# A change to a kernel

A Trainium2 kernel in raw Bass. Each change is traced through the code before it is run; then its result is given, and at the end why.

## The inputs

From the reference program:

~~~python
kernel_name = 'mk_flamingo_gated_d2_seqx_r4_f7d096'
~~~

The reference program's inputs, by name, type and shape:

~~~text
x: float32 [1, 2048, 256]
ctx_2048: float32 [1, 1601, 512]
mask_BxS2_if0: int32 [1, 1601]
mask_BxS2_ik0: int32 [1, 1601]
g_xattn: float32 [2]
g_ffn: float32 [2]
L0_xattn_W_in: float32 [256, 256]
L0_xattn_b_in: float32 [256]
L0_xattn_g_res: float32 [256]
L0_xattn_g_init: float32 [512]
L0_ffn_router_w: float32 [256, 8]
L0_ffn_router_b: float32 [8]
L0_ffn_w1: float32 [8, 256, 2048]
L0_ffn_w2: float32 [8, 1024, 256]
L1_xattn_b: float32 [1]
L1_ffn_rw1: float32 [256, 1024]
L1_ffn_rb1: float32 [1024]
L1_ffn_rw2: float32 [1024, 8]
L1_ffn_rb2: float32 [8]
L1_ffn_w1: float32 [8, 256, 1024]
L1_ffn_b1: float32 [8, 1024]
L1_ffn_w2: float32 [8, 1024, 256]
L1_ffn_b2: float32 [8, 256]
~~~

## The kernel

This version passes the check below. Parts that the changes do not touch are left out, as marked.

~~~python
from contextlib import ExitStack
import numpy as np
import concourse.bass as bass
from concourse import mybir
F32 = mybir.dt.float32
F32R = mybir.dt.float32r
I32 = mybir.dt.int32
U32 = mybir.dt.uint32
BF16 = mybir.dt.bfloat16
ALU = mybir.AluOpType
ACT = mybir.ActivationFunctionType
AX = mybir.AxisListType
P = 128
D = 256
T = 2048
NC = T // P
S2 = 1601
NK = 13
REM = S2 - 12 * P
E = 8
FF = 1024
NT0 = T // P + E - 1
NT1 = 2 * T // P + E - 1
EPS = 1e-5
MASKED = -1e30
BEYOND = -3e38
C_ID, C_L, C_L2, C_U, C_ONE = 0, 128, 256, 384, 512
# ... lines 28 to 34 stand in the diff
    a = np.exp(-dt)
    j = np.arange(P)
    gap = (j[None, :] - j[:, None]).astype(np.float64)
    c[:, C_ID:C_ID + P] = np.eye(P)
    c[:, C_L:C_L + P] = np.where(gap >= 0, np.power(a, np.maximum(gap, 0)), 0.0)
    c[:, C_L2:C_L2 + P] = np.power(a, np.minimum(gap + P, 60.0))
# ... lines 41 to 54 left out
class Chain:
    def __init__(self, sem):
        self.sem, self.n = sem, 0
    def step(self, e, made):
        self.n += 1
        made.then_inc(self.sem, 1)
        e.wait_ge(self.sem, self.n)
def build(nc, cst, x, ctx_2048, plen, kmask, g_xattn, g_ffn, W_in, b_in, g_res, g_init, rw0, rb0, w01, w02,
          att_b, rw1, rb1, rw2, rb2, w11, w12, b12, out):
    es = ExitStack()
    with es:
        def sb(name, shape, dt=F32):
            return es.enter_context(nc.sbuf_tensor(name, shape, dt))[:, :]
        def sem(name):
            return es.enter_context(nc.semaphore(name))
        X = sb("X", [P, NC * D]).rearrange("p (c d) -> p c d", d=D)
        WS = [sb(f"WS{i}", [P, 6144]) for i in range(2)]
        KS = sb("KS", [P, E * NK * P], F32R).rearrange("p (h k) -> p h k", h=E)
        V = sb("V", [P, NK * D]).rearrange("p (c d) -> p c d", d=D)
        Z0 = sb("Z0", [P, 4096])
        Z1 = sb("Z1", [P, 4096])
        QS = [sb(f"QS{i}", [P, 2048], F32R).rearrange("p (h q) -> p h q", h=4) for i in range(2)]
        AK = [sb(f"AK{i}", [P, 1024], F32R).rearrange("p (h c) -> p h c", h=8) for i in range(2)]
        AU = [sb(f"AU{i}", [P, 512], F32R).rearrange("p (h c) -> p h c", h=4) for i in range(2)]
# ... lines 79 to 93 stand in the diff
            assert at[0] <= SMN, at[0]
            return SM[:, at[0] - n:at[0]]
        ident, ones = CT[:, C_ID:C_ID + P], CT[:, C_ONE:C_ONE + P]
        gates, tg, attb, gres = sm(4), sm(4), sm(1), sm(2)
        rw0s, rb0s, rb1s, rw2s, rb2s = sm(16), sm(8), sm(8), sm(64), sm(8)
        ssk, ssv, rs, mb = sm(NK), sm(NK), sm(NK), sm(NK)
        st6, mv, rst, rst2, nh = sm(NC * 6), sm(NC * 2), sm(NC), sm(NC), sm(16)
        flag = sm(4)
# ... lines 102 to 110 stand in the diff
        hoh = sm(NK * NC).rearrange("p (j c) -> p j c", c=NC)
        LOH = Z0[:, 2304:2304 + NK * P].rearrange("p (j q) -> p j q", q=P)
        iota128 = CT[:, C_I128:C_I128 + P]
        Win = Z0[:, 0:512].rearrange("p (k n) -> p k n", k=2)
# ... lines 115 to 121 stand in the diff
        XN, XT = HIN, HT
        FXL = [Z0[:, 256 * i:256 * i + 256] for i in range(2)]
        FXT = [Z0[:, 512 + 256 * i:768 + 256 * i] for i in range(2)]
# ... lines 125 to 131 stand in the diff
        MP = [Z0[:, 3328 + 16 * i:3344 + 16 * i] for i in range(2)]
        MX = Z0[:, 3360:3364]
        RT = Z0[:, 3368:3384]
        GR0 = [WS[1][:, 2048 + 256 * i:2304 + 256 * i] for i in range(NC)]
        PT = [Z1[:, 512 * i:512 * i + 512] for i in range(8)]
        PT += [WS[0][:, 2048 + 512 * i:2560 + 512 * i] for i in range(8)]
        ACC = [WS[i][:, 0:2048] for i in range(2)]
        PIECE = 402
        XR = [Z1[:, 256 * i:256 * i + 256] for i in range(4)]
        XG = [Z1[:, 1024 + 1024 * i:2048 + 1024 * i].rearrange("p (k q) -> p k q", k=2) for i in range(2)]
        HR = [Z1[:, 3072 + 512 * i:3584 + 512 * i] for i in range(2)]
        LT = Z0[0:8, 2048:2560]
# ... lines 144 to 168 stand in the diff
        a_silu, v_h, a_h = sem("a_silu"), sem("v_h"), sem("a_h")
        v_x2, v_qn, p_q, t_q, a_q, t_pc, v_pc, v_m, t_m, a_m = (
            sem(n) for n in ("v_x2", "v_qn", "p_q", "t_q", "a_q", "t_pc", "v_pc", "v_m", "t_m", "a_m"))
        t_s, a_p, p_acc, t_v, a_ot, a_rec, t_rec, v_rt, t_ot, v_ot, v_x3 = (
# ... lines 173 to 181 stand in the diff
        def val_done(n, kc, hh):
            before = 80 * n + 4 * kc + 4 * max(0, (kc - 1) // 2)
            return before + hh + (5 if kc and kc % 2 == 0 else 1)
# ... lines 185 to 217 left out
        def _(e):
            def turned(ring, key, ins, done):
# ... lines 220 to 222 left out
                if ring["free"].get(b):
                    e.wait_ge(*ring["free"][b])
# ... lines 225 to 270 left out
            for c in range(NC + 1):
                if c < NC:
                    e.wait_ge(v_xn, c + 1)
# ... lines 274 to 276 left out
                    e.transpose(PB[4 + c % 2][:, P:2 * P], XN[c % 4][:, P:2 * P], ident).then_inc(t_xn, 1)
# ... lines 278 to 284 left out
                             stop=True).then_inc(t_lg, 1)
            def ranks(l):
                n = E * NC * (1 + l)
# ... lines 288 to 294 stand in the diff
            e.matmul(PB[4][:, 0:1], CT[0:1, C_ONE:C_ONE + P], flag[0:1, 1:2], start=True, stop=True).then_inc(t_flag, 1)
            def experts(l, nt, ring, extra):
                up_n = 2 * FF if l == 0 else FF
                def turn_x(i):
                    e.wait_ge(d_xl[l][i % 2], landed(i, 2))
                    turned(ring, ("x", l, i), [FXL[i % 2][:, k * P:k * P + P] for k in range(2)],
                           (a_tr[l], ring["n"] + 1)).then_inc(t_tr[l], 1)
                    bank_of["xt", l, i] = ring["n"]
                def up(c):
                    i, n = divmod(c, 2)
                    w = WS[i % 2][:, 0:2 * up_n].rearrange("p (k n) -> p k n", k=2)
                    if n == 0:
                        e.wait_ge(a_tr[l], bank_of["xt", l, i])
                        e.wait_ge(d_up[l][i % 2], landed(i, 2))
# ... lines 309 to 320 left out
                def down(c):
# ... lines 322 to 325 left out
                    if n == 0:
                        e.wait_ge(d_down[l][i % 2], landed(i, 2))
                        if i >= 2:
                            e.wait_ge(v_y[l], i - 1)
# ... lines 330 to 343 left out
            def keys(c):
                if c % 2 == 0 and 1 <= c // 2 <= NK:
                    k = c // 2 - 1
                    e.wait_ge(v_ka, k + 1)
                    for f in range(2):
                        t = turned(ring0, ("k", k, f), [AK[k % 2][:, 4 * f + h, :].bitcast(F32) for h in range(4)],
                                   (a_tr[0], ring0["n"] + 1))
                        t.then_inc(t_tr[0], 1)
# ... lines 352 to 401 left out
            def values(n, kc):
# ... lines 403 to 407 left out
                for hh in range(4):
                    e.matmul(PB[6][32 * hh:32 * hh + 32, :], V[:, kc, (4 * hf + hh) * 32:(4 * hf + hh) * 32 + 32],
                             PT[(g + hh) % 16], start=kc == 0, stop=kc == NK - 1,
                             tile_position=(0, 32 * hh)).then_inc(t_v, 1)
# ... lines 412 to 434 left out
            for g in range(4):
                for t4 in range(4):
                    c = 4 * g + t4
                    e.wait_ge(v_xr, c + 1)
                    turned(ring, ("xr", c), [XR[c % 4][:, k * P:k * P + P] for k in range(2)],
                           (v_xg, c + 1)).then_inc(t_xr, 1)
                for f in range(9):
                    if f < 8:
# ... lines 443 to 445 left out
                        if m == 0:
                            e.wait_ge(d_rw1, 16)
# ... lines 448 to 460 left out
                    c = 4 * g + t4
                    t = e.transpose(PB[7][:, c * E:c * E + E], LT[:, t4 * P:t4 * P + P], ident[0:8, 0:8])
# ... lines 463 to 468 stand in the diff
        def _(e):
            def stats(c):
                vc.step(e, e.bn_stats(st6[:, 6 * c:6 * c + 6], X[:, c, :]))
                e.bn_aggr(mv[:, 2 * c:2 * c + 2], st6[:, 6 * c:6 * c + 6]).then_inc(vc.sem, 1)
                vc.n += 1
            def inv_std(a=0, b=NC):
                e.wait_ge(vc.sem, vc.n)
                e.tensor_scalar(rst[:, a:b], var[:, a:b], EPS, None, ALU.add).then_inc(v_pw, 1)
            e.memset(CK[:, 12, :], 0.0).then_inc(v_pad, 1)
            e.memset(V[:, 12, :], 0.0).then_inc(v_pad, 1)
# ... lines 479 to 495 left out
            e.tensor_tensor(LOH, lo.unsqueeze(2).broadcast_to([P, NK, P]),
                            iota128.unsqueeze(1).broadcast_to([P, NK, P]), ALU.is_equal).then_inc(v_loh, 1)
# ... lines 498 to 507 left out
            e.scalar_tensor_tensor(cn[:, 15:16], CT[:, C_LAST:C_LAST + 1], wrp[:, 2:3], cn[:, 15:16],
                                   ALU.mult, ALU.add).then_inc(v_cn, 1)
# ... lines 510 to 516 left out
            e.tensor_scalar(rs, rs, 1.0 / (2 * D), EPS, ALU.mult, ALU.add).then_inc(v_pw, 1)
            e.wait_ge(p_pw, 1)
            vc.step(e, e.tensor_scalar(rs, rs, float(np.float32(np.exp(-0.001))), None, ALU.mult))
            def evac_dep(c):
                e.wait_ge(t_dep, c + 1)
                if c >= 2:
                    e.wait_ge(d_dep[c % 2], landed(c - 2, 2))
                e.tensor_tensor(DR[c % 2], PB[6 + c % 2][:, 0:D], bIB, ALU.add).then_inc(v_dep, 1)
            e.wait_ge(d_small, 192)
            for c in range(NK):
                if c >= 3:
                    e.wait_ge(t_dep, c - 1)
                e.scalar_tensor_tensor(U3[c % 3], CK[:, c, :], rs[:, c:c + 1], gIB, ALU.mult, ALU.mult).then_inc(v_u, 1)
# ... lines 530 to 539 left out
            e.tensor_scalar(rst2, rst2, EPS, None, ALU.add).then_inc(v_pw, 1)
            e.wait_ge(p_pw, 3)
            vc.step(e, e.tensor_tensor(rst2, rst2, rst, ALU.mult))
            for k in range(2):
                e.tensor_scalar(Win[:, k, :], Win[:, k, :], gres[:, k:k + 1], None, ALU.mult).then_inc(v_win, 1)
            for c in range(NC + 2):
                if c < NC:
                    if c >= 4:
                        e.wait_ge(t_hin, c - 3)
                    e.tensor_scalar(HIN[c % 4], X[:, c, :], mean[:, c:c + 1], rst2[:, c:c + 1], ALU.subtract,
                                    ALU.mult).then_inc(v_hin, 1)
                b = c - 2
                if 0 <= b < NC:
                    e.wait_ge(t_h, b + 1)
                    e.wait_ge(d_dg[b % 4], landed(b, 4))
# ... lines 555 to 557 left out
                    e.scalar_tensor_tensor(X[:, b, :], DG[b % 4], tg[:, 0:1], X[:, b, :], ALU.mult,
                                           ALU.add).then_inc(v_x1, 1)
                    e.wait_ge(v_x1, b + 1)
                    stats(b)
            def route(l, rb, nt, logits):
                picks = 1 + l
                cc = NC * picks
# ... lines 565 to 577 left out
                if picks == 1:
                    e.tensor_tensor(a3, l3, m1.unsqueeze(2).broadcast_to([P, NC, E]), ALU.subtract).then_inc(v_la[l], 1)
                    e.wait_ge(a_ex[l], 1)
                    vc.step(e, e.tensor_reduce(pr[:, 0:NC], a3, AX.X, ALU.add))
                    vc.step(e, e.reciprocal(pr[:, 0:NC], pr[:, 0:NC]))
                else:
                    vc.step(e, e.scalar_tensor_tensor(l3, oh[:, 0:NC, :], -3.0e38, l3, ALU.mult, ALU.add))
                    pick(1, m2)
                    e.tensor_tensor(tt, m2, m1, ALU.subtract).then_inc(v_la[l], 1)
                    e.wait_ge(a_ex[l], 1)
# ... lines 588 to 590 left out
                e.tensor_scalar(pr[:, 0:cc], pr[:, 0:cc], tg[:, 2 + l:3 + l], None, ALU.mult).then_inc(v_oh[l], 1)
                e.wait_ge(t_rank[l], 1)
                seg = CT[:, C_SEG:C_SEG + n] if picks == 2 else CT[:, C_SEG16:C_SEG16 + n]
                vc.step(e, e.tensor_tensor_scan(inc[:, 0:n], seg, PB[5][:, 0:n], 0.0, ALU.mult, ALU.add))
                vc.step(e, e.tensor_tensor(rk[:, 0:n], inc[:, 0:n], PB[5][:, 0:n], ALU.subtract))
                vc.step(e, e.tensor_tensor(rk[:, 0:n], rk[:, 0:n], PB[4][:, 0:n], ALU.add))
# ... lines 597 to 631 stand in the diff
            vc.step(e, e.tensor_copy(MBH[:, 0:NK], mb))
            vc.step(e, e.tensor_tensor(MBH[:, NK:2 * NK], mb, MBH[:, 0:NK].bitcast(F32), ALU.subtract))
            vc.step(e, e.tensor_copy(ssk, mski))
            e.tensor_reduce(flag[:, 0:1], ssk, AX.X, ALU.max).then_inc(v_flag, 1)
            e.wait_ge(t_flag, 1)
            e.tensor_reduce(flag[0:1, 1:2], PB[4][0:1, 0:P], AX.X, ALU.max).then_inc(v_flag, 1)
            e.wait_ge(t_flag, 2)
            e.tensor_scalar(flag[:, 2:3], PB[4][:, 0:1], 32.0 ** -0.5, None, ALU.mult).then_inc(v_flag, 1)
            e.wait_ge(v_flag, 3)
            def experts(l, nt, extra):
                def gated(c):
                    h = FS[c % 4]
                    e.wait_ge(t_up[l], 2 * c + 2)
                    e.wait_ge(a_silu, c + 1)
                    e.tensor_tensor(h, h, PB[2 * (c % 2) + 1], ALU.mult).then_inc(v_h, 1)
                def out_row(i):
                    y = PB[6 + i % 2][:, 0:D]
                    e.wait_ge(t_down[l], 2 * i + 2)
# ... lines 650 to 659 stand in the diff
                    if c >= 2 and c % 2 == 0:
                        out_row((c - 2) // 2)
                    extra(c)
            def keys(c):
                if c % 2 == 1 and c // 2 < NK:
# ... lines 665 to 669 left out
                    if k >= 2:
                        e.wait_ge(t_tr[0], bank_of["kt", k - 2, 1])
                    e.tensor_copy(a[:, :, 0:32], k3).then_inc(vc.sem, 1)
                    vc.n += 1
                    e.tensor_copy(a[:, :, 32:64], k3)
                    for j, o in ((0, 96), (1, 98)):
                        e.tensor_copy(a[:, :, o:o + 1], MBH[:, j * NK + k:j * NK + k + 1].bitcast(F32)
                                      .unsqueeze(1).broadcast_to([P, E, 1]))
                    e.wait_ge(vc.sem, vc.n)
# ... lines 679 to 686 stand in the diff
                e.tensor_scalar(rst2[:, a:b], rst[:, a:b], flag[:, 2:3], None, ALU.mult).then_inc(v_qn, 1)
            def split(j):
# ... lines 689 to 695 left out
                e.tensor_tensor(au[:, :, 99:100], MX.unsqueeze(2), au[:, :, 97:98].bitcast(F32),
                                ALU.subtract).then_inc(v_m, 1)
# ... lines 698 to 721 left out
            def into_x(n, part):
# ... lines 723 to 727 left out
                elif part == 1:
                    e.wait_ge(t_ot, n + 1)
                    e.wait_ge(v_rt, n + 1)
                    e.tensor_tensor(OT.rearrange("p (g d) -> p g d", d=32),
                                    PB[bank_of["o", n]].rearrange("p (g d) -> p g d", d=32),
                                    RT.unsqueeze(2).broadcast_to([P, 16, 32]), ALU.mult).then_inc(v_ot, 1)
                elif part == 2:
                    e.wait_ge(v_ot, n + 1)
                    e.scalar_tensor_tensor(v, OT.rearrange("p (c d) -> p c d", c=4), tg[:, 1:2], v, ALU.mult,
                                           ALU.add).then_inc(v_x3, 1)
                elif part >= 4 and hf:
                    e.wait_ge(v_x3, n + 1)
# ... lines 740 to 750 left out
            e.wait_ge(t_v, 640)
            for g in range(4):
                for t4 in range(4):
# ... lines 754 to 759 stand in the diff
                    if g >= 2:
                        e.wait_ge(t_hr, 8 * (g - 2) + 8)
                    e.tensor_copy(XG[g % 2][:, :, t4 * P:t4 * P + P],
                                  PB[bank_of["xr", c]][:, 0:D].rearrange("p (k q) -> p k q", k=2)).then_inc(v_xg, 1)
                e.wait_ge(t_lm, 8 * g + 8)
                if g:
                    e.wait_ge(t_lt, g)
# ... lines 767 to 786 stand in the diff
            e.dma_start(CK[:, 0:12, :], ctx_2048[0:12 * P, 0:D].rearrange("(c p) d -> p c d", p=P)).then_inc(d_ctx, 16)
            e.wait_ge(v_pad, 2)
            e.dma_start(CK[0:REM, 12, :], ctx_2048[12 * P:S2, 0:D]).then_inc(d_ctx, 16)
            e.dma_start(V[:, 0:12, :], ctx_2048[0:12 * P, D:2 * D].rearrange("(c p) d -> p c d", p=P)).then_inc(d_ctx, 16)
            e.dma_start(V[0:REM, 12, :], ctx_2048[12 * P:S2, D:2 * D]).then_inc(d_ctx, 16)
# ... lines 792 to 802 stand in the diff
                e.activation(PB[4][:, 0:D], CK[:, c, :], ACT.Square, accum_out=ssk[:, c:c + 1]).then_inc(a_ss, 1)
                e.activation(PB[5][:, 0:D], V[:, c, :], ACT.Square, accum_out=ssv[:, c:c + 1]).then_inc(a_ss, 1)
                e.wait_ge(a_ss, 2 * c + 2)
            for c in range(NC):
# ... lines 807 to 809 left out
                e.activation(HT[c % 4], PB[4 + c % 2][:, 0:D], ACT.Copy).then_inc(a_ht, 1)
            for c in range(NC):
                e.wait_ge(t_xn, c + 1)
                if c >= 4:
                    e.wait_ge(t_lg, c - 3)
                e.activation(XT[c % 4], PB[4 + c % 2][:, 0:D], ACT.Copy).then_inc(a_xt, 1)
            e.wait_ge(v_la[0], 1)
            e.activation(la, la, ACT.Exp).then_inc(a_ex[0], 1)
            def experts(l, nt, extra):
                def turn_x(i):
                    e.wait_ge(t_tr[l], bank_of["xt", l, i])
                    if i >= 2:
                        e.wait_ge(t_up[l], (2 - l) * 2 * (i - 1))
                    e.activation(FXT[i % 2], PB[bank_of["x", l, i]][:, 0:D], ACT.Copy).then_inc(a_tr[l], 1)
                def gated(c):
                    i, n = divmod(c, 2)
                    e.wait_ge(t_up[l], 2 * c + 1 if l == 0 else c + 1)
                    if c >= 4:
                        e.wait_ge(t_down[l], c - 3)
                    if l == 0:
                        e.activation(FS[c % 4], PB[2 * (c % 2)], ACT.Silu).then_inc(a_silu, 1)
                    else:
                        for j in range(4):
                            o = 2 * FF + 4 * n + j
                            t = e.activation(FS[c % 4][:, j * P:j * P + P], PB[c % 4][:, j * P:j * P + P], ACT.Silu,
                                             bias=WS[i % 2][:, o:o + 1])
                        t.then_inc(a_h, 1)
                turn_x(0)
                for c in range(2 * nt + 1):
                    if c < 2 * nt:
                        gated(c)
                    if c % 2 == 0 and c // 2 + 1 < nt:
                        turn_x(c // 2 + 1)
                    extra(c)
            def keys(c):
                if c % 2 == 0 and 1 <= c // 2 <= NK:
                    k = c // 2 - 1
                    for f in range(2):
                        e.wait_ge(t_tr[0], bank_of["kt", k, f])
# ... lines 849 to 877 left out
            def scores(n, kc, hh):
                g = 52 * n + 4 * kc + hh
                e.wait_ge(t_s, g + 1)
                if g >= 16:
                    m, rest = divmod(g - 16, 52)
                    k, h = divmod(rest, 4)
                    e.wait_ge(t_v, val_done(m, k, h))
# ... lines 885 to 887 left out
            def attended(n):
                e.wait_ge(t_v, 80 * n + 80)
                if n:
                    e.wait_ge(v_x3, n)
# ... lines 892 to 902 left out
            e.wait_ge(v_la[1], 1)
            e.activation(tt, tt, ACT.Exp).then_inc(a_ex[1], 1)
            experts(1, NT1, lambda c: None)
        @block.gpsimd
        def _(e):
            e.memset(zero, 0.0).then_inc(p_set, 1)
# ... lines 909 to 927 left out
            e.wait_ge(d_dep[0], landed(NK - 1, 2))
            e.wait_ge(d_dep[1], landed(NK - 2, 2))
            for c in range(NC):
                if c >= 4:
                    e.wait_ge(v_x1, c - 3)
# ... lines 933 to 951 stand in the diff
                c = 4 * qg + t4
                a, qt = AK[j % 2], QT[j % 2]
                q3 = qt.rearrange("p (h d) -> p h d", h=4)
                e.wait_ge(v_qn, 2 if qg else 1)
                if j < 2:
                    e.wait_ge(t_tr[0], bank_of["kt", NK - 1, 1])
                    for o, v in ((96, 1.0), (97, 0.0), (98, 1.0), (99, 0.0)):
                        e.memset(a[:, 0:4, o:o + 1].bitcast(F32), v)
                else:
                    e.wait_ge(t_q, j - 1)
                pc.step(e, e.tensor_scalar(qt, X[:, c, hf * P:hf * P + P], mean[:, c:c + 1], rst2[:, c:c + 1],
                                           ALU.subtract, ALU.mult))
# ... lines 964 to 976 stand in the diff
                for t4 in range(4):
                    for i in range(16):
                        if n == 1 and t4 == 2 and i == 5:
                            power(rst[:, 4:NC], 6)
                        if i == (12 if n == 1 and t4 == 2 else 6) and 4 * n + t4 + 2 < 32:
                            queries(4 * n + t4 + 2)
                        yield
            def scores(n, kc, hh):
# ... lines 985 to 989 left out
                if kc == 1:
                    if n >= 2:
                        e.wait_ge(t_v, 80 * (n - 1))
                    e.tensor_tensor(acc, PT[(g - 4) % 16], PT[g % 16], ALU.add).then_inc(p_acc, 1)
                else:
                    e.wait_ge(p_acc, acc_done(n, kc - 2, hh))
# ... lines 996 to 1019 stand in the diff
            for c in range(0, NC, 4):
                e.dma_start(X[:, c:c + 4, :], x[c * P:(c + 4) * P, :].rearrange("(c p) d -> p c d", p=P)).then_inc(d_x, 16)
            e.dma_start(gIB, g_init[:, 0:D].partition_broadcast(P)).then_inc(d_small, 16)
            e.dma_start(bIB, b_in.partition_broadcast(P)).then_inc(d_small, 16)
            e.dma_start(Win, W_in.rearrange("(k p) n -> p k n", p=P)).then_inc(d_small, 16)
            e.dma_start(gres, g_res).then_inc(d_small, 16)
            e.dma_start(gates[:, 0:2], g_xattn.partition_broadcast(P)).then_inc(d_small, 16)
            e.dma_start(gates[:, 2:4], g_ffn.partition_broadcast(P)).then_inc(d_small, 16)
            e.dma_start(attb, att_b.partition_broadcast(P)).then_inc(d_small, 16)
            e.dma_start(rw0s.rearrange("p (k n) -> p k n", k=2), rw0.rearrange("(k p) n -> p k n", p=P)).then_inc(d_small, 16)
            e.dma_start(rb0s, rb0.partition_broadcast(P)).then_inc(d_small, 16)
            e.dma_start(rb1s, rb1).then_inc(d_small, 16)
            e.dma_start(rw2s.rearrange("p (k n) -> p k n", k=8), rw2.rearrange("(k p) n -> p k n", p=P)).then_inc(d_small, 16)
            e.dma_start(rb2s, rb2.partition_broadcast(P)).then_inc(d_small, 16)
# ... lines 1034 to 1095 stand in the diff
    import concourse.bacc as bacc
    from concourse.bass_utils import run_bass_kernel_spmd
    def arr(a, *shape):
        return np.ascontiguousarray(np.asarray(a).reshape(shape))
# ... lines 1100 to 1107 left out
    ins = {
# ... lines 1109 to 1130 left out
        "w12": blocks(L1_ffn_w2, 8),
        "b12": arr(L1_ffn_b2, E, D),
    }
    nc = bacc.Bacc("TRN2", target_bir_lowering=False, num_devices=1)
    args, arrays = {}, {}
# ... lines 1136 to 1142 stand in the diff
~~~

## The check

Each version is built for the chip and then run in the instruction-level simulator with its race detector on. The run must end, and the outputs must be finite and agree with the reference within bounds. A version can fail by a data race, a semaphore race, a deadlock, NaN or inf, wrong values, a read of memory that it has not written, or a refusal by the build. The simulator fills memory that was never written with NaN and refuses most reads of bytes that still belong to an earlier tile.

## Change 1, to the kernel above

~~~diff
--- before.py
+++ after.py
@@ -28,7 +28,7 @@
 C_SEG, C_IO8, C_IOT, C_TP, C_SEG16 = 640, 896, 904, 944, 960
 C_PAD, C_LAST, C_UI, C_I128 = 1088, 1089, 1090, 1218
 C_N = 1346
-SMN = 2960
+SMN = 3112
 def constants():
     c = np.zeros((P, C_N), np.float32)
     dt = -np.log(-np.expm1(-0.001))
@@ -79,15 +79,15 @@
         MBH = sb("MBH", [P, 2 * NK], F32R)
         CT = sb("CT", [P, C_N])
         SM = sb("SM", [P, SMN])
-        SI = sb("SI", [P, 128], I32)
+        SI = sb("SI", [P, 168], I32)
         CK = Z1[:, 0:NK * D].rearrange("p (c d) -> p c d", d=D)
         PQ = es.enter_context(nc.psum_tensor("PQ", [P, 2048], F32))[:, :]
         PB = [PQ[:, 512 * i:512 * i + 512] for i in range(4)]
         PB += [es.enter_context(nc.psum_tensor(f"PB{i}", [P, 512], F32))[:, :] for i in range(4, 8)]
         def scratch(name, rows):
             return nc.dram_tensor(name, [rows, D], F32, kind="Internal").ap()
-        dep_d, xs0, ys0, xs1, ys1 = (scratch(n, r) for n, r in (
-            ("dep_d", NK * P), ("xs0", NT0 * P), ("ys0", NT0 * P), ("xs1", NT1 * P), ("ys1", NT1 * P)))
+        dep_d, xn0, xn1, yd = (scratch(n, r) for n, r in (
+            ("dep_d", NK * P), ("xn0", P + T), ("xn1", P + T), ("yd", P + T)))
         at = [0]
         def sm(n):
             at[0] += n
@@ -102,9 +102,12 @@
         lg, la, OH = sm(NC * E), sm(NC * E), sm(2 * NC * E)
         inc, rk = sm(2 * NC * E), sm(2 * NC * E)
         m1, m2, pr, tt, pos = sm(NC), sm(NC), sm(2 * NC), sm(NC), sm(2 * NC)
-        cnt, nti, bi, bas = sm(E), sm(E), sm(E), sm(E)
-        mxx, sc7 = sm(80), sm(280)
+        nti, bi, bas, far = sm(E), sm(E), sm(E), sm(E)
+        tile, lane, tabp, row = sm(2 * NC), sm(2 * NC), sm(40), sm(2 * NC)
+        mxx, sc7 = sm(40), sm(280)
+        VW = V.rearrange("p c d -> p (c d)")
         plugi, posi, eidi, ntii, mski = SI[:, 0:16], SI[:, 16:48], SI[:, 48:88], SI[:, 88:96], SI[:, 96:109]
+        tabi = SI[:, 128:168]
         leni, poi, poh = SI[:, 109:122], SI[:, 56:69], SI[:, 69:82]
         lenf, vv, hi, lo = sm(NK), sm(NK), sm(NK), sm(NK)
         hst, cn, wrp = sm(NC), sm(NC), sm(4)
@@ -115,7 +118,7 @@
         gIB, bIB = Z0[:, 512:768], Z0[:, 768:1024]
         U3 = [Z0[:, 1024 + 256 * i:1280 + 256 * i] for i in range(3)]
         DR = [Z0[:, 1792 + 256 * i:2048 + 256 * i] for i in range(2)]
-        zero = WS[1][:, 3072:5120]
+        zero = Z1[:, 3584:3840]
         HIN = [WS[1][:, 256 * i:256 * i + 256] for i in range(4)]
         HT = [WS[1][:, 1024 + 256 * i:1280 + 256 * i] for i in range(4)]
         DG = [WS[1][:, 2048 + 256 * i:2304 + 256 * i] for i in range(4)]
@@ -125,7 +128,6 @@
         FS = [Z0[:, 1024 + 512 * i:1536 + 512 * i] for i in range(4)]
         FY = [Z0[:, 3072 + 256 * i:3328 + 256 * i] for i in range(2)]
         FB = [Z0[:, 3584 + 256 * i:3840 + 256 * i] for i in range(2)]
-        GR = [Z1[:, 256 * i:256 * i + 256] for i in range(8)]
         RW1 = Z0[:, 0:2048].rearrange("p (k n) -> p k n", k=2)
         QT = [Z0[:, 2048 + 128 * i:2176 + 128 * i] for i in range(2)]
         REC, OT = Z0[:, 2304:2816], Z0[:, 2816:3328]
@@ -144,25 +146,25 @@
         mean = mv.rearrange("p (c s) -> p c s", s=2)[:, :, 0]
         var = mv.rearrange("p (c s) -> p c s", s=2)[:, :, 1]
         d_plen, d_x, d_cst, d_ctx, d_small = (sem(n) for n in ("d_plen", "d_x", "d_cst", "d_ctx", "d_small"))
-        d_clear = [sem("d_clear0"), sem("d_clear1")]
+        d_zero = [sem("d_zero0"), sem("d_zero1")]
         d_dep = [sem(f"d_dep{i}") for i in range(2)]
         d_dg = [sem(f"d_dg{i}") for i in range(4)]
-        d_sc = [[sem(f"d_sc{l}{i}") for i in range(4)] for l in range(2)]
+        d_xn = [[sem(f"d_xn{l}{i}") for i in range(4)] for l in range(2)]
         d_up = [[sem(f"d_up{l}{i}") for i in range(2)] for l in range(2)]
         d_down = [[sem(f"d_down{l}{i}") for i in range(2)] for l in range(2)]
         d_bias = [sem(f"d_bias{i}") for i in range(2)]
         d_xl = [[sem(f"d_xl{l}{i}") for i in range(2)] for l in range(2)]
         d_y = [[sem(f"d_y{l}{i}") for i in range(2)] for l in range(2)]
-        d_gr = [[sem(f"d_gr{l}{i}") for i in range((NC, 8)[l])] for l in range(2)]
-        d_rw1, d_out = sem("d_rw1"), sem("d_out")
+        d_yd = [sem(f"d_yd{g}") for g in range(4)]
+        d_rw1, d_res = sem("d_rw1"), sem("d_res")
         v_pad, p_set, a_tg = sem("v_pad"), sem("p_set"), sem("a_tg")
         v_len, t_plg, v_loh, v_hst, v_cn, v_plug = (sem(n) for n in ("v_len", "t_plg", "v_loh", "v_hst", "v_cn", "v_plug"))
         a_ss, v_pw, p_pw = sem("a_ss"), sem("v_pw"), sem("p_pw")
         v_u, t_dep, v_dep, v_win = sem("v_u"), sem("t_dep"), sem("v_dep"), sem("v_win")
         v_hin, t_hin, a_ht, t_h, v_x1 = sem("v_hin"), sem("t_hin"), sem("a_ht"), sem("t_h"), sem("v_x1")
         v_xn, t_xn, a_xt, t_lg = sem("v_xn"), sem("t_xn"), sem("a_xt"), sem("t_lg")
-        v_la, a_ex, v_oh, t_rank, v_pos, v_eid, v_xs = (
-            [sem(f"{n}{l}") for l in range(2)] for n in ("v_la", "a_ex", "v_oh", "t_rank", "v_pos", "v_eid", "v_xs"))
+        v_la, a_ex, v_oh, t_rank, v_slot, t_tab, v_tab, v_eid = (
+            [sem(f"{n}{l}") for l in range(2)] for n in ("v_la", "a_ex", "v_oh", "t_rank", "v_slot", "t_tab", "v_tab", "v_eid"))
         v_flag, t_flag, v_mbh, v_ka, t_ka = (sem(n) for n in ("v_flag", "t_flag", "v_mbh", "v_ka", "t_ka"))
         t_tr, a_tr, t_up, t_down, v_y = (
             [sem(f"{n}{l}") for l in range(2)] for n in ("t_tr", "a_tr", "t_up", "t_down", "v_y"))
@@ -173,9 +175,14 @@
             sem(n) for n in ("t_s", "a_p", "p_acc", "t_v", "a_ot", "a_rec", "t_rec", "v_rt", "t_ot", "v_ot", "v_x3"))
         t_xr, v_xr, v_xg, t_hr, a_hr, t_lm, v_lt, t_lt = (
             sem(n) for n in ("t_xr", "v_xr", "v_xg", "t_hr", "a_hr", "t_lm", "v_lt", "t_lt"))
-        v_x4 = sem("v_x4")
         vc = Chain(sem("v_own"))
         pc = Chain(sem("p_own"))
+        def slot_table(l):
+            nt, cc = (NT0, NT1)[l], NC * (1 + l)
+            lanes = WS[1][:, 4096 - cc * P:4096].rearrange("p (q n) -> p q n", n=P)
+            hot = WS[1][:, 4096:4096 + cc * nt].rearrange("p (q t) -> p q t", t=nt)
+            vals = (WS[1][:, 4608:4608 + 2 * cc * nt] if l == 0 else VW[:, 0:2 * cc * nt])
+            return lanes, hot, vals.rearrange("p (q s t) -> p q s t", s=2, t=nt)
         bank_of = {}
         def landed(i, slots):
             return 16 * (i // slots + 1)
@@ -288,7 +295,17 @@
                 e.wait_ge(v_oh[l], 1)
                 e.matmul(PB[4][:, 0:n], CT[:, C_U:C_U + P], OH[:, 0:n], start=True, stop=True)
                 e.matmul(PB[5][:, 0:n], ones, OH[:, 0:n], start=True, stop=True).then_inc(t_rank[l], 1)
+            def tables(l):
+                nt, cc = (NT0, NT1)[l], NC * (1 + l)
+                lanes, _, vals = slot_table(l)
+                for q in range(cc):
+                    if q % 8 == 0:
+                        e.wait_ge(v_slot[l], q // 8 + 1)
+                    t = e.matmul(PB[6][:, 0:2 * nt], lanes[:, q, :], vals[:, q, :, :].rearrange("p s t -> p (s t)"),
+                                 start=q == 0, stop=q == cc - 1)
+                t.then_inc(t_tab[l], 1)
             ranks(0)
+            tables(0)
             e.wait_ge(v_flag, 1)
             e.matmul(PB[4][0:1, 0:P], flag[:, 0:1], ident, start=True, stop=True).then_inc(t_flag, 1)
             e.wait_ge(v_flag, 2)
@@ -463,6 +480,7 @@
                 t.then_inc(t_lt, 1)
             e.wait_ge(v_xg, NC)
             ranks(1)
+            tables(1)
             ring1 = {"banks": (4, 5), "n": 0, "free": {}}
             experts(1, NT1, ring1, lambda c: None)
         @block.vector
@@ -597,35 +615,55 @@
                 last = inc[:, 0:n].rearrange("p (e c) -> p e c", e=E)[:, :, cc - 1]
                 vc.step(e, e.tensor_scalar(ntii, last, float(P - 1), None, ALU.add))
                 vc.step(e, e.tensor_single_scalar(ntii, ntii, 7, ALU.arith_shift_right))
-                vc.step(e, e.tensor_scalar(nti, ntii, 1.0, None, ALU.max))
+                vc.step(e, e.tensor_scalar(nti, ntii, 1.0, -1.0, ALU.max, ALU.add))
                 vc.step(e, e.tensor_tensor_scan(bi, ones[:, 0:E], nti, 0.0, ALU.mult, ALU.add))
                 vc.step(e, e.tensor_tensor(bas, bi, nti, ALU.subtract))
-                vc.step(e, e.tensor_scalar(bas, bas, float(P), None, ALU.mult))
+                vc.step(e, e.tensor_scalar(bas, bas, float(P), float(7 * P), ALU.mult, ALU.add))
+                vc.step(e, e.scalar_tensor_tensor(far, CT[:, C_IO8:C_IO8 + E], float(P), bas, ALU.mult, ALU.subtract))
                 r3 = rk[:, 0:n].rearrange("p (e c) -> p e c", e=E)
+                i3 = inc[:, 0:n].rearrange("p (e c) -> p e c", e=E)
+                vc.step(e, e.scalar_tensor_tensor(i3, r3, float(P), far.unsqueeze(2).broadcast_to([P, E, cc]), ALU.is_lt,
+                                                  ALU.mult))
                 vc.step(e, e.tensor_tensor(r3, r3, bas.unsqueeze(2).broadcast_to([P, E, cc]), ALU.add))
+                vc.step(e, e.tensor_tensor(rk[:, 0:n], rk[:, 0:n], inc[:, 0:n], ALU.add))
                 vc.step(e, e.tensor_tensor(rk[:, 0:n], rk[:, 0:n], OH[:, 0:n], ALU.mult))
                 vc.step(e, e.tensor_reduce(pos[:, 0:cc], rk[:, 0:n].rearrange("p (e c) -> p c e", e=E), AX.X, ALU.add))
-                e.tensor_copy(posi[:, 0:cc], pos[:, 0:cc]).then_inc(v_pos[l], 1)
-                b7 = sc7[:, 0:nt * 7].rearrange("p (t e) -> p t e", e=7)
-                vc.step(e, e.tensor_tensor(b7, CT[:, C_IOT:C_IOT + nt].unsqueeze(2).broadcast_to([P, nt, 7]),
-                                           bi[:, 0:7].unsqueeze(1).broadcast_to([P, nt, 7]), ALU.is_ge))
-                vc.step(e, e.tensor_reduce(mxx[:, 0:nt], b7, AX.X, ALU.add))
-                e.tensor_copy(eidi[:, 0:nt], mxx[:, 0:nt]).then_inc(v_eid[l], 1)
+                vc.step(e, e.tensor_copy(posi[:, 0:cc], pos[:, 0:cc]))
+                vc.step(e, e.tensor_single_scalar(posi[:, 0:cc], posi[:, 0:cc], 7, ALU.arith_shift_right))
+                vc.step(e, e.tensor_copy(tile[:, 0:cc], posi[:, 0:cc]))
+                vc.step(e, e.scalar_tensor_tensor(lane[:, 0:cc], tile[:, 0:cc], -float(P), pos[:, 0:cc], ALU.mult, ALU.add))
+                lanes, hot, vals = slot_table(l)
+                vc.step(e, e.tensor_tensor(hot, CT[:, C_IOT:C_IOT + nt].unsqueeze(1).broadcast_to([P, cc, nt]),
+                                           tile[:, 0:cc].unsqueeze(2).broadcast_to([P, cc, nt]), ALU.is_equal))
+                for k in range(picks):
+                    vc.step(e, e.tensor_tensor(row[:, k * NC:(k + 1) * NC], CT[:, C_TP:C_TP + NC],
+                                               lane[:, k * NC:(k + 1) * NC], ALU.subtract))
+                e.scalar_tensor_tensor(vals[:, :, 0, :], row[:, 0:cc].unsqueeze(2).broadcast_to([P, cc, nt]),
+                                       float(P - 1), hot, ALU.add, ALU.mult)
+                e.tensor_tensor(vals[:, :, 1, :], hot, pr[:, 0:cc].unsqueeze(2).broadcast_to([P, cc, nt]), ALU.mult)
+                for q in range(0, cc, 8):
+                    e.tensor_tensor(lanes[:, q:q + 8, :], iota128.unsqueeze(1).broadcast_to([P, 8, P]),
+                                    lane[:, q:q + 8].unsqueeze(2).broadcast_to([P, 8, P]), ALU.is_equal).then_inc(v_slot[l], 1)
+                nd = nt - E
+                b7 = sc7[:, 0:nd * 7].rearrange("p (t e) -> p t e", e=7)
+                vc.step(e, e.tensor_tensor(b7, CT[:, C_IOT:C_IOT + nd].unsqueeze(2).broadcast_to([P, nd, 7]),
+                                           bi[:, 0:7].unsqueeze(1).broadcast_to([P, nd, 7]), ALU.is_ge))
+                vc.step(e, e.tensor_reduce(mxx[:, 0:nd], b7, AX.X, ALU.add))
+                e.tensor_copy(eidi[:, E:nt], mxx[:, 0:nd]).then_inc(v_eid[l], 1)
+                e.wait_ge(t_tab[l], 1)
+                e.tensor_scalar(tabi[:, 0:nt], PB[6][:, 0:nt], CT[:, C_TP:C_TP + 1], -1.0, ALU.add,
+                                ALU.add).then_inc(v_tab[l], 1)
+                e.tensor_copy(tabp[:, 0:nt], PB[6][:, nt:2 * nt]).then_inc(v_tab[l], 1)
             inv_std()
             e.wait_ge(p_pw, 4)
             for c in range(NC):
                 if c >= 4:
                     e.wait_ge(t_xn, c - 3)
+                    e.wait_ge(d_xn[0][c % 4], landed(c - 4, 4))
                 e.tensor_scalar(XN[c % 4], X[:, c, :], mean[:, c:c + 1], rst[:, c:c + 1], ALU.subtract,
                                 ALU.mult).then_inc(v_xn, 1)
             e.wait_ge(t_lg, NC)
             route(0, rb0s, NT0, PB[6][:, 0:NC * E].rearrange("p (c e) -> p c e", e=E))
-            e.wait_ge(t_xn, NC)
-            for c in range(NC):
-                if c >= 4:
-                    e.wait_ge(d_sc[0][c % 4], landed(c - 4, 4))
-                e.tensor_scalar(XN[c % 4], X[:, c, :], mean[:, c:c + 1], rst[:, c:c + 1], ALU.subtract,
-                                ALU.mult).then_inc(v_xs[0], 1)
             vc.step(e, e.tensor_scalar(mb[:, 0:NK], mski, -MASKED, MASKED, ALU.mult, ALU.add))
             vc.step(e, e.tensor_scalar(mb[:, 0:NK], mb[:, 0:NK], attb[:, 0:1], None, ALU.add))
             vc.step(e, e.tensor_tensor(mb[:, 12:13], mb[:, 12:13], CT[:, C_PAD:C_PAD + 1], ALU.add))
@@ -650,10 +688,11 @@
                     if i >= 2:
                         e.wait_ge(d_y[l][i % 2], landed(i - 2, 2))
                     if l == 0:
-                        e.tensor_copy(FY[i % 2], y).then_inc(v_y[l], 1)
+                        e.tensor_scalar(FY[i % 2], y, tabp[:, i:i + 1], None, ALU.mult).then_inc(v_y[l], 1)
                     else:
                         e.wait_ge(d_bias[i % 2], landed(i, 2))
-                        e.tensor_tensor(FY[i % 2], y, FB[i % 2], ALU.add).then_inc(v_y[l], 1)
+                        vc.step(e, e.tensor_tensor(FY[i % 2], y, FB[i % 2], ALU.add))
+                        e.tensor_scalar(FY[i % 2], FY[i % 2], tabp[:, i:i + 1], None, ALU.mult).then_inc(v_y[l], 1)
                 for c in range(2 * nt + 1):
                     if c < 2 * nt and l == 0:
                         gated(c)
@@ -679,8 +718,8 @@
                     e.tensor_tensor(a[:, :, 64:96], k3, a[:, :, 0:32].bitcast(F32), ALU.subtract).then_inc(v_ka, 1)
             experts(0, NT0, keys)
             def added(c):
-                e.wait_ge(d_gr[0][c], 16)
-                e.scalar_tensor_tensor(X[:, c, :], GR0[c], pr[:, c:c + 1], X[:, c, :], ALU.mult, ALU.add).then_inc(v_x2, 1)
+                e.wait_ge(d_yd[c // 4], 16)
+                e.tensor_tensor(X[:, c, :], X[:, c, :], GR0[c], ALU.add).then_inc(v_x2, 1)
                 e.wait_ge(v_x2, c + 1)
                 stats(c)
             def query_norms(a, b):
@@ -754,6 +793,7 @@
                     c = 4 * g + t4
                     if c >= 4:
                         e.wait_ge(t_xr, c - 3)
+                        e.wait_ge(d_xn[1][c % 4], landed(c - 4, 4))
                     e.tensor_scalar(XR[c % 4], X[:, c, :], mean[:, c:c + 1], rst[:, c:c + 1], ALU.subtract,
                                     ALU.mult).then_inc(v_xr, 1)
                     e.wait_ge(t_xr, c + 1)
@@ -767,20 +807,7 @@
                 e.tensor_copy(LT, PB[6][0:8, :]).then_inc(v_lt, 1)
             e.wait_ge(t_lt, 4)
             route(1, rb2s, NT1, PB[7][:, 0:NC * E].rearrange("p (c e) -> p c e", e=E))
-            e.wait_ge(t_xr, NC)
-            for c in range(NC):
-                if c >= 4:
-                    e.wait_ge(d_sc[1][c % 4], 2 * landed(c - 4, 4))
-                e.tensor_scalar(XR[c % 4], X[:, c, :], mean[:, c:c + 1], rst[:, c:c + 1], ALU.subtract,
-                                ALU.mult).then_inc(v_xs[1], 1)
             experts(1, NT1, lambda c: None)
-            for c in range(NC):
-                for k in range(2):
-                    s = (2 * c + k) % 8
-                    e.wait_ge(d_gr[1][s], landed(c, 4))
-                    e.scalar_tensor_tensor(X[:, c, :], GR[s], pr[:, k * NC + c:k * NC + c + 1], X[:, c, :], ALU.mult,
-                                           ALU.add).then_inc(v_x4, 1)
-                    e.wait_ge(v_x4, 2 * c + k + 1)
         @block.scalar
         def _(e):
             e.dma_start(CT, cst).then_inc(d_cst, 16)
@@ -792,11 +819,8 @@
             e.dma_start(mski, kmask).then_inc(d_ctx, 16)
             e.wait_ge(d_small, 192)
             e.wait_ge(p_set, 1)
-            for i, buf, nt in ((0, xs0, NT0), (1, xs1, NT1)):
-                v = buf.rearrange("(p r) d -> p (r d)", p=P)
-                for r in range(0, nt, 8):
-                    k = min(8, nt - r)
-                    e.dma_start(v[:, r * D:(r + k) * D], zero[:, 0:k * D]).then_inc(d_clear[i], 16)
+            for l, buf in ((0, xn0), (1, xn1)):
+                e.dma_start(buf[0:P, :], zero).then_inc(d_zero[l], 16)
             e.activation(tg, gates, ACT.Tanh).then_inc(a_tg, 1)
             e.wait_ge(d_ctx, 80)
             for c in range(NK):
@@ -933,19 +957,30 @@
                 e.indirect_dma_start(DG[c % 4], None, dep_d, bass.IndirectOffsetOnAxis(
                     ap=plugi[:, c:c + 1].bitcast(U32), axis=0)).then_inc(d_dg[c % 4], 16)
             power(rst, 4)
-            e.wait_ge(v_pos[0], 1)
-            e.wait_ge(d_clear[0], 48)
-            for c in range(NC):
-                e.wait_ge(v_xs[0], c + 1)
-                e.indirect_dma_start(xs0, bass.IndirectOffsetOnAxis(ap=posi[:, c:c + 1].bitcast(U32), axis=0),
-                                     XN[c % 4], None).then_inc(d_sc[0][c % 4], 16)
-            def fetched(g):
-                for c in range(4 * g, 4 * g + 4):
-                    e.indirect_dma_start(GR0[c], None, ys0, bass.IndirectOffsetOnAxis(
-                        ap=posi[:, c:c + 1].bitcast(U32), axis=0)).then_inc(d_gr[0][c], 16)
-            e.wait_ge(d_y[0][0], landed(NT0 - 1, 2))
-            e.wait_ge(d_y[0][1], landed(NT0 - 2, 2))
-            e.wait_ge(v_y[0], NT0)
+            def experts(l, nt, xn, into, **add):
+                def fetch(i):
+                    if i >= 2:
+                        e.wait_ge(t_tr[l], bank_of["xt", l, i - 2])
+                    e.indirect_dma_start(FXL[i % 2], None, xn, bass.IndirectOffsetOnAxis(
+                        ap=tabi[:, i:i + 1].bitcast(U32), axis=0)).then_inc(d_xl[l][i % 2], 16)
+                def give(i):
+                    e.wait_ge(v_y[l], i + 1)
+                    if i:
+                        e.wait_ge(d_y[l][(i - 1) % 2], landed(i - 1, 2))
+                    e.indirect_dma_start(into, bass.IndirectOffsetOnAxis(ap=tabi[:, i:i + 1].bitcast(U32), axis=0),
+                                         FY[i % 2], None, **add).then_inc(d_y[l][i % 2], 16)
+                e.wait_ge(v_tab[l], 2)
+                for z in d_zero:
+                    e.wait_ge(z, 16)
+                for i in range(4):
+                    e.wait_ge(d_xn[l][i], landed(NC - 1, 4))
+                fetch(0)
+                fetch(1)
+                for i in range(nt):
+                    if i + 2 < nt:
+                        fetch(i + 2)
+                    give(i)
+            experts(0, NT0, xn0, yd)
             def queries(j):
                 n, t4 = divmod(j, 4)
                 qg, hf = divmod(n, 2)
@@ -964,13 +999,8 @@
                 e.tensor_copy(a[:, 0:4, 64:96], q3)
                 pc.step(e, e.tensor_copy(a[:, 0:4, 0:32], q3))
                 e.tensor_tensor(a[:, 0:4, 32:64], q3, a[:, 0:4, 0:32].bitcast(F32), ALU.subtract).then_inc(p_q, 1)
-            fetched(0)
             power(rst[:, 0:4], 5)
-            queries(0)
-            queries(1)
-            for g in range(1, 4):
-                fetched(g)
-            for j in range(2, 6):
+            for j in range(6):
                 queries(j)
             def maxima(n):
                 yield
@@ -996,24 +1026,10 @@
                     e.tensor_tensor(acc, acc, PT[g % 16], ALU.add).then_inc(p_acc, 1)
             interleaved(maxima, scores, lambda *a: None, lambda n: None, lambda n: None, lambda n, part: None)
             power(rst, 7)
-            e.wait_ge(v_pos[1], 1)
-            e.wait_ge(d_clear[1], 80)
-            for c in range(NC):
-                e.wait_ge(v_xs[1], c + 1)
-                for k in range(2):
-                    j = k * NC + c
-                    e.indirect_dma_start(xs1, bass.IndirectOffsetOnAxis(ap=posi[:, j:j + 1].bitcast(U32), axis=0),
-                                         XR[c % 4], None).then_inc(d_sc[1][c % 4], 16)
-            e.wait_ge(d_y[1][0], landed(NT1 - 1, 2))
-            e.wait_ge(d_y[1][1], landed(NT1 - 2, 2))
-            for c in range(NC):
-                if c >= 4:
-                    e.wait_ge(v_x4, 2 * (c - 4) + 2)
-                for k in range(2):
-                    s = (2 * c + k) % 8
-                    j = k * NC + c
-                    e.indirect_dma_start(GR[s], None, ys1, bass.IndirectOffsetOnAxis(
-                        ap=posi[:, j:j + 1].bitcast(U32), axis=0)).then_inc(d_gr[1][s], 16)
+            e.wait_ge(d_res, 64)
+            experts(1, NT1, xn1, out, compute_op=ALU.add)
+            for i in range(2):
+                e.wait_ge(d_y[1][i], landed(NT1 - 1 - (NT1 - 1 - i) % 2, 2))
         @block.sync
         def _(e):
             e.dma_start(leni, plen).then_inc(d_plen, 16)
@@ -1034,62 +1050,73 @@
             for c in range(NK):
                 e.wait_ge(v_dep, c + 1)
                 e.dma_start(dep_d[c * P:(c + 1) * P, :], DR[c % 2]).then_inc(d_dep[c % 2], 16)
-            def experts(l, nt, xs, ys, w_up, w_down):
+            def experts(l, nt, w_up, w_down, free):
                 up_n = 4 * FF if l == 0 else 2 * FF + 8
                 regs = {}
+                def row(i, n):
+                    return bass.ds(regs[i] * n, n) if i >= E else slice(i * n, i * n + n)
                 def load_up(i):
                     if i >= 2:
                         e.wait_ge(t_up[l], (2 - l) * 2 * (i - 1))
                         if l == 1:
                             e.wait_ge(a_h, 2 * (i - 1))
-                    regs[i] = e.value_load(eidi[0:1, i:i + 1], min_val=0, max_val=E - 1)
-                    e.dma_start(WS[i % 2][:, 0:up_n], w_up[bass.ds(regs[i] * P, P), :]).then_inc(d_up[l][i % 2], 16)
+                    if i >= E:
+                        if i == E:
+                            e.wait_ge(v_eid[l], 1)
+                        regs[i] = e.value_load(eidi[0:1, i:i + 1], min_val=0, max_val=E - 1)
+                    e.dma_start(WS[i % 2][:, 0:up_n], w_up[row(i, P), :]).then_inc(d_up[l][i % 2], 16)
                 def load_down(i):
                     if i >= 2:
                         e.wait_ge(t_down[l], 2 * (i - 2) + 2)
-                    e.dma_start(WS[i % 2][:, 4096:6144], w_down[bass.ds(regs[i] * P, P), :]).then_inc(d_down[l][i % 2], 16)
+                    e.dma_start(WS[i % 2][:, 4096:6144], w_down[row(i, P), :]).then_inc(d_down[l][i % 2], 16)
                     if l == 1:
                         if i >= 2:
                             e.wait_ge(v_y[l], i - 1)
-                        e.dma_start(FB[i % 2], b12[bass.ds(regs[i], 1), :].partition_broadcast(P)
-                                    ).then_inc(d_bias[i % 2], 16)
-                def load_x(i):
-                    if i >= 2:
-                        e.wait_ge(t_tr[l], bank_of["xt", l, i - 2])
-                    e.dma_start(FXL[i % 2], xs[i * P:(i + 1) * P, :]).then_inc(d_xl[l][i % 2], 16)
+                        e.dma_start(FB[i % 2], b12[row(i, 1), :].partition_broadcast(P)).then_inc(d_bias[i % 2], 16)
                 for i in range(2):
-                    load_x(i)
+                    free(i)
                     load_up(i)
                     load_down(i)
-                load_x(2)
                 for c in range(1, 2 * nt + 1):
                     i = c // 2
                     if c % 2:
                         if i + 2 < nt:
                             load_up(i + 2)
-                        if i + 3 < nt:
-                            load_x(i + 3)
-                    else:
-                        if i + 1 < nt:
-                            load_down(i + 1)
-                        e.wait_ge(v_y[l], i)
-                        e.dma_start(ys[(i - 1) * P:i * P, :], FY[(i - 1) % 2]).then_inc(d_y[l][(i - 1) % 2], 16)
-            e.wait_ge(v_eid[0], 1)
-            for i in range(4):
-                e.wait_ge(d_sc[0][i], 64)
-            e.wait_ge(d_clear[0], 48)
-            e.wait_ge(d_clear[1], 80)
-            experts(0, NT0, xs0, ys0, w01, w02)
+                    elif i + 1 < nt:
+                        load_down(i + 1)
+            for c in range(NC):
+                e.wait_ge(v_xn, c + 1)
+                e.dma_start(xn0[(c + 1) * P:(c + 2) * P, :], XN[c % 4]).then_inc(d_xn[0][c % 4], 16)
+            def free0(i):
+                if i == 1:
+                    e.wait_ge(t_tab[0], 1)
+                    for k in range(4):
+                        e.wait_ge(d_xn[0][k], landed(NC - 1, 4))
+            experts(0, NT0, w01, w02, free0)
+            for i in range(2):
+                e.wait_ge(d_y[0][i], landed(NT0 - 1 - (NT0 - 1 - i) % 2, 2))
+            for g in range(4):
+                e.dma_start(WS[1][:, 2048 + 1024 * g:3072 + 1024 * g].rearrange("p (c d) -> p c d", d=D),
+                            yd[P + 512 * g:P + 512 * g + 512, :].rearrange("(c p) d -> p c d", p=P)).then_inc(d_yd[g], 16)
             e.wait_ge(t_down[0], 2 * NT0)
             e.dma_start(RW1, rw1.rearrange("(k p) n -> p k n", p=P)).then_inc(d_rw1, 16)
-            e.wait_ge(v_eid[1], 1)
-            for i in range(4):
-                e.wait_ge(d_sc[1][i], 128)
-            experts(1, NT1, xs1, ys1, w11, w12)
-            for c in range(NC):
-                e.wait_ge(v_x4, 2 * c + 2)
-                e.dma_start(out[c * P:(c + 1) * P, :], X[:, c, :]).then_inc(d_out, 16)
-            e.wait_ge(d_out, 16 * NC)
+            for g in range(4):
+                e.wait_ge(v_x3, 2 * g + 2)
+                e.dma_start(out[P + 512 * g:P + 512 * g + 512, :].rearrange("(c p) d -> p c d", p=P),
+                            X[:, 4 * g:4 * g + 4, :]).then_inc(d_res, 16)
+            e.wait_ge(t_v, 640)
+            def stored():
+                for c in range(NC):
+                    e.wait_ge(v_xr, c + 1)
+                    e.dma_start(xn1[(c + 1) * P:(c + 2) * P, :], XR[c % 4]).then_inc(d_xn[1][c % 4], 16)
+            def free1(i):
+                if i == 1:
+                    stored()
+                    e.wait_ge(t_tab[1], 1)
+            experts(1, NT1, w11, w12, free1)
+            e.wait_ge(d_res, 64)
+            for i in range(2):
+                e.wait_ge(d_y[1][i], landed(NT1 - 1 - (NT1 - 1 - i) % 2, 2))
 def kernel(x, ctx_2048, mask_BxS2_if0, mask_BxS2_ik0, g_xattn, g_ffn, L0_xattn_W_in, L0_xattn_b_in, L0_xattn_g_res,
            L0_xattn_g_init, L0_ffn_router_w, L0_ffn_router_b, L0_ffn_w1, L0_ffn_w2, L1_xattn_b, L1_ffn_rw1,
            L1_ffn_rb1, L1_ffn_rw2, L1_ffn_rb2, L1_ffn_w1, L1_ffn_b1, L1_ffn_w2, L1_ffn_b2):
@@ -1136,7 +1163,7 @@
     for name, a in ins.items():
         arrays["in_" + name] = a
         args[name] = nc.dram_tensor("in_" + name, a.shape, mybir.dt.from_np(a.dtype), kind="ExternalInput").ap()
-    out = nc.dram_tensor("out_0", (T, D), F32, kind="ExternalOutput").ap()
+    out = nc.dram_tensor("out_0", (P + T, D), F32, kind="ExternalOutput").ap()
     build(nc, out=out, **args)
     r = run_bass_kernel_spmd(nc, [arrays], core_ids=[0])
-    return np.asarray(r.results[0]["out_0"]).reshape(1, T, D)
+    return np.ascontiguousarray(np.asarray(r.results[0]["out_0"])[P:].reshape(1, T, D))
~~~

### Trace

1. Hunks in order.
- `SMN` goes to 3112 and `SI` to 168 columns. DRAM scratch becomes `xn0`, `xn1`, `yd`, each P+T rows.
- New small tensors `far, tile, lane, tabp, row, tabi`, and the view `VW`.
- `zero` moves to `Z1[:, 3584:3840]`; `GR` is dropped.
- New semaphores `d_zero, d_xn, d_yd, d_res, v_slot, t_tab, v_tab`.
- `slot_table` puts `lanes` and `hot` in WS[1], and `vals` in WS[1] or V.
- TensorE: `tables(l)` accumulates into PB[6].
- VectorE `route`: new slot numbering, table operands, `eidi[:, E:nt]`, `tabi`, `tabp`. The second normalising passes go, and `out_row` scales by `tabp`.
- ScalarE clears rows 0:128 of `xn0` and `xn1`.
- GpSimd gathers `FXL` and scatters `FY` into `yd`, or adds it into `out`.
- Sync: static weights for i < 8, stores of XN and XR, `yd` loads, residual stores. `out` gains 128 rows.

2. SM space. Removed: `cnt` 8 and 40 of `mxx`. Added: `far` 8 and 32+32+40+32 = 136. The net is +96 and `SMN` grows by 152, so the assert holds. The SBUF total formed from the printed lines is 212,144 bytes a partition.

3. Slot numbers. `nti` = max(tiles,1)−1, `bas` = 128·prefix+896, `far` = 128e−`bas`.
- A rank r < 128 gives pos = 128e+r, tile e. A rank r ≥ 128 gives pos ≥ 1024, tile 8 upward.
- Extra tiles number at most 15 of nd = 23−8 = 15, and at most 31 of nd = 39−8 = 31.
- `C_TP` spans columns 944:960; `constants()` is left out there. If it holds 128c+p, a filled lane n sums to TP−n+127, and adding n−1 would give token+126, two short of row token+128.
- If it holds 128c+p+1, the table gives TP−n+127+(n+1)−1 = token+128, and an empty lane gives n, a zero row. The offsets 127 and −1 fit this form. The deciding lines are left out, so the question stays open.

4. Regions of `slot_table`.
- l=0: `lanes` 2048:4096, `hot` 4096:4464, `vals` 4608:5344. XN and XT lie in 0:2048, which is disjoint. DG (2048:3072) is last read by VectorE before `v_x1`, which VectorE itself waits on.
- l=1: `lanes` 0:4096, `hot` 4096:5344, `vals` 2496 columns of V's 3328. VectorE has passed `wait_ge(t_v, 640)`, so the reads of V are over.
- WS[1] weight loads wait on `t_tab[l]`, and for l=0 also on `d_xn[0][k]` ≥ 64.

5. PB[6]. `tables(0)` waits on `v_slot[0]`, raised after the chained logit reads. The later `down` write to PB[6] depends on a gather that follows `v_tab` = 2, so both table reads are finished. The two `vals` writes carry no increment, but the `v_slot` increment sits on a later instruction of the same strictly ordered queue. That closes the bank question.

6. Early WS[0] load, l=0. `free0(0)` waits for nothing. It follows the `v_xn` waits, and no printed line uses WS[0] before attention. For l=1 the load follows `t_v` ≥ 640. ScalarE and GpSimd writes to PT and ACC feed matmuls counted in `t_v`, by `80 * n` per group.

7. Bias load in `load_down(0)` for l=1. `FB[0]` is Z0 3584:3840. `RW1` 0:2048, `LT` 2048:2560, `OT` up to 3328 and `RT` up to 3384 all lie below it, so none of these overlaps it.

8. Deadlock check on sync, l=1. `stored()` runs in `free1(1)`, before any wait on `t_tab[1]`. VectorE at c=4 waits `d_xn[1][0]` ≥ 16, supplied after `v_xr` ≥ 1. `load_up(2)` waits `t_up` ≥ 2 and `a_h` ≥ 2, supplied by tile 0, whose weights are already issued. GpSimd order is fetch 0, 1, 2, give 0, fetch 3, and so on. `fetch(i+2)` needs turn i, which does not depend on `give(i)`. `out_row(i)` needs `give(i-2)`, issued after `fetch(i)`. No cycle forms.

9. `zero` moved into Z1. It sits past `CK` (0:3328) but inside `PT[7]` (3584:4096) and `HR[1]`. The clear DMAs read it. GpSimd waits on both `d_zero` values before its first expert gather, and attention follows the experts, so the later writes are ordered.

10. Scatter targets. Empty lane n writes row n of `yd` or `out`. Filled lanes write distinct token rows ≥ 128, so indices within one DMA are unique, as the Trainium skill page "DMA: Bandwidth & Descriptors" requires. `give(i)` waits `d_y[(i-1)%2]` ≥ landed(i−1): for i=1 that is 16 on slot 0, for i=22 it is 176 on slot 1. Successive scatters are therefore serialised. With one pick per token, all `yd` rows 128:2176 are written. The final waits are 192 on slot 0 (i=22) and 176 on slot 1 (i=21).

11. `yd` loads into WS[1] 2048:6144. Sync waits on `d_y[0]` for tiles 22 and 21. Those follow `v_y` and `t_down`, so the weight reads are done. `added(c)` waits `d_yd[c//4]`. ACC[1] is 0:2048 and does not overlap.

12. Residual stores wait `v_x3` ≥ 2g+2, covering both halves of query group g. After the removal of the `v_x4` block, no printed line writes X again. Four DMAs give `d_res` = 64, and only the full count is waited on.

13. Accumulating scatter into `out`. `compute_op=ALU.add` is issued from GpSimd, the engine that page names for accumulation. The same page says an accumulate reads its destination and writes it later. Who writes `out[0:128]` before the first add? The residual stores start at row `P + 512 * g`, and the clear loop covers only `xn0` and `xn1`. No line writes those rows.
- Layer 1 has 39·128 = 4992 lanes for 4096 picks, so 896 lanes are empty on every input and add into rows 0:127.
- The first such add reads bytes never written, filled with NaN. The value added is (y+FB)·0 = 0, so the row stays NaN.
- The host slices `[P:]` away, but the read itself happens inside the run, on every schedule.

14. Removed waits. GpSimd loses `v_y[0]` ≥ NT0, but `give(22)` waits for the same value. `FXL[0]` is Z0 0:256, where `Win` lived; the first gather follows `v_tab[0]`, well after `t_h`. For l=1, `RW1` reads end before `t_lt` ≥ 4, which precedes `route(1)`. The `queries` write `QT` at Z0 2048:2304, inside `FS[2]`, after `v_y` = 23, when all `down` reads are over. `tabi` for l=1 is rewritten long after the l=0 scatters have landed.

15. Weighing. No race or cycle was found in steps 4 to 14, and step 3 rests on an omitted constant. The one fault certain from the printed lines is the accumulate onto unwritten `out[0:128]` in the layer-1 experts. The check lists a read of unwritten memory as a failure, so the forecast is that the run is expected to stop there. A pass remains possible if the NaN stays in the discarded rows unremarked.

Verdict before the run: it reads memory that it has not written, or goes out of bounds (chance of passing: 42 in 100).

### Result

The version passed the check. It also gave the right result on a Trainium2 chip.

## Why change 1 passed

A near version failed with a data race:

~~~text
RaceCondition: Single-core race (core 0)
WRITE(Z1) without proper synchronization with prior op READ(Z1) that updates d_zero1 to 16, but this WRITE only waited on d_zero1 >= 0. The prior op is SDMA packets on HWDGE queue of Activation (qActDynamicHW) engines 0 (#7 on engine 0).
Prior Instruction I-9224 : ACT DMACopy out=[dt.float32@xn1_set:[[256, 1], [1, 256]]] in=[dt.float32@Z1_set+3584:[[4096, 1], [1, 256]]] queue=qActDynamicHW mode=Copy oob_is_err=True cce_op=AluOpType.bypass single_packet=False ant_dge_precooked=True  update:S[d_zero1]+=16
[cut]
~~~

From that version to this one (the hunks that bear on the fault; 9 others are left out):

~~~diff
--- before.py
+++ after.py
@@ -119,5 +119,5 @@
         U3 = [Z0[:, 1024 + 256 * i:1280 + 256 * i] for i in range(3)]
         DR = [Z0[:, 1792 + 256 * i:2048 + 256 * i] for i in range(2)]
-        zero = Z1[0:1, 3584:3840]
+        zero = Z1[:, 3584:3840]
         HIN = [WS[1][:, 256 * i:256 * i + 256] for i in range(4)]
         HT = [WS[1][:, 1024 + 256 * i:1280 + 256 * i] for i in range(4)]
@@ -818,5 +821,5 @@
             e.wait_ge(p_set, 1)
             for l, buf in ((0, xn0), (1, xn1)):
-                e.dma_start(buf[0:1, :], zero).then_inc(d_zero[l], 16)
+                e.dma_start(buf[0:P, :], zero).then_inc(d_zero[l], 16)
             e.activation(tg, gates, ACT.Tanh).then_inc(a_tg, 1)
             e.wait_ge(d_ctx, 80)
@@ -968,5 +971,6 @@
                                          FY[i % 2], None, **add).then_inc(d_y[l][i % 2], 16)
                 e.wait_ge(v_tab[l], 2)
-                e.wait_ge(d_zero[l], 16)
+                for z in d_zero:
+                    e.wait_ge(z, 16)
                 for i in range(4):
                     e.wait_ge(d_xn[l][i], landed(NC - 1, 4))
~~~

The most exposed place is `zero = Z1[:, 3584:3840]`. Those bytes also belong to `PT[7]` and `HR[1]` (both Z1 3584:4096), and two ScalarE-queue DMAs read them to clear `xn0` and `xn1`, each raising its own `d_zero[l]`.

The deciding rule is in the Trainium skill page "DMA: Bandwidth & Descriptors": only the full count of 16 shows that a DMA has finished, and completion is not first-in-first-out per issuing engine.

`for z in d_zero: e.wait_ge(z, 16)` makes GpSimd wait for both clears before its first layer-0 expert gather. The experts depend on that gather and attention follows them, so later writes to these bytes come after both reads.

The near version had `e.wait_ge(d_zero[l], 16)`, so `d_zero1` was first waited on in layer 1, after attention. Its message matches: I-9224 reads `Z1_set+3584` into `xn1_set`, and a write to Z1 "only waited on d_zero1 >= 0". The writer is not named; it is likely the `PT[7]` write in attention. The kernel before the change kept `zero` in WS[1] and had sync wait on both `d_clear` counts before loading weights there.

The adds into `out[0:128]`, which no printed line writes first, stay in rows that `[P:]` discards. What those rows held is not shown by either run. The chip run also gave the right result.

The trace in hindsight. Step 15 went wrong, in the conclusion it drew from step 13. Step 13's facts hold: 39·128 − 4096 = 896 empty lanes add into `out[0:128]`, which no printed line writes beforehand. Step 15 then called this "The one fault certain from the printed lines" and forecast that "the run is expected to stop there".

It took the check's list of failures to mean that a DMA accumulate onto unwritten DRAM stops the run. The check does list a read of unwritten memory among the failures, but the refusal it states for the simulator is of bytes still belonging to an earlier tile; unwritten memory is filled with NaN, and this read did not stop the run. The question was therefore whether the NaN could spread. No printed line reads `out` other than the add into the same row, filled lanes address rows of 128 and up, and `[P:]` drops the rest. The passing version still has this read, and it did no harm in either run.

Step 9 found the line that mattered and closed it correctly. The counts in steps 2, 4, 10 and 11 recount as written.

To carry over. When a DMA's source is moved into SBUF bytes that are reused later, check that every DMA reading it is covered by a semaphore wait before the first overwrite. For an accumulating DMA into unwritten spare float32 DRAM rows, follow whether those rows are read again or returned before forecasting a failure.
